# A change to a kernel

A Trainium2 kernel in raw Bass. Each change is traced through the code before it is run; then its result is given, and at the end why.

## The inputs

From the reference program:

~~~python
kernel_name = 'mk_vit_tower_d1_tok_img512_r4_bef040'
~~~

The reference program's inputs, by name, type and shape:

~~~text
x: float32 [128, 3, 224, 224]
L0_tok_W: float32 [128, 2352]
L0_tok_b: float32 [128]
L0_tok_class_token: float32 [1, 128]
L0_tok_pos_embed: float32 [65, 128]
L0_attn_W_ih: float32 [512, 128]
L0_attn_W_hh: float32 [512, 128]
L0_attn_b_ih: float32 [512]
L0_attn_b_hh: float32 [512]
L0_ffn_router_w: float32 [16, 128]
L0_ffn_router_b: float32 [16]
L0_ffn_w1: float32 [16, 512, 128]
L0_ffn_b1: float32 [16, 512]
L0_ffn_w2: float32 [16, 128, 512]
L0_ffn_b2: float32 [16, 128]
~~~

## The kernel

This version passes the check below. Parts that the changes do not touch are left out, as marked.

~~~python
from contextlib import ExitStack
import numpy as np
import concourse.bass as bass
from concourse import mybir
P = 128
B, C, IMG, GRID, HID = 128, 3, 224, 8, 128
PATCH = IMG // GRID
IN_D = C * PATCH * PATCH
T = GRID * GRID + 1
KC = IN_D // P
KREST = IN_D - KC * P
KBIAS = 64
KS = 9
E, FF = 16, 512
FC = FF // P
TOKENS = T * B
HALVES = 2
ROWS = HALVES * P
CAP = TOKENS + ROWS
TILES_B = (2 * TOKENS - E) // ROWS + E
# ... lines 21 to 31 stand in the diff
PACK, SEND = 7, 14
NO_TOKEN = 1 << 20
CT = 5
C_ID, C_TRI, C_ONE, C_IOTA, C_EBASE, C_TOK, C_BSC, C_POW, C_J = np.cumsum([0, P, P, P, U * E, E, T, 4, 1]).tolist()
C_END = C_J + TILES_B
def constants():
    c = np.zeros((P, C_END), np.float32)
    c[:, C_ID:C_TRI] = np.eye(P)
    c[:, C_TRI:C_ONE] = np.triu(np.ones((P, P)), 1)
# ... lines 41 to 47 stand in the diff
    return c
class At:
    def __init__(self, reg, at, width):
        self.reg, self.at, self.width = reg, at, width
    def __add__(self, k):
        return At(self.reg, self.at + k, self.width)
    def __sub__(self, k):
        return self + -k
    def within(self, low, high):
        return self.reg is not None or low <= self.at <= high
    def val(self):
        return self.at if self.reg is None else self.reg * self.width + self.at
    def mod(self, m):
        assert self.width % m == 0 or self.reg is None
        return self.at % m
    def div(self, m):
        assert self.width % m == 0 or self.reg is None
        return self.at // m if self.reg is None else self.reg * (self.width // m) + self.at // m
def tower(nc, x, w, w_rest, cls, pos, w_ih, w_hh, b_ih, b_hh, rw, rb, we, b1, b2, const, out):
    F32, F16, I32 = mybir.dt.float32, mybir.dt.float16, mybir.dt.int32
    ALU, ACT, AX = mybir.AluOpType, mybir.ActivationFunctionType, mybir.AxisListType
    ctx = ExitStack()
    with ctx:
        def sb(name, shape, dt=F32):
            return ctx.enter_context(nc.sbuf_tensor(name, shape, dt))
        def sem(name):
            return ctx.enter_context(nc.semaphore(name))
        sent = nc.dram_tensor("sent", [E * CAP + ROWS, ROW], F32, kind="Internal").ap()
        back = nc.dram_tensor("back", [2 * TOKENS, HID], F32, kind="Internal").ap()
        cst = sb("cst", [P, C_END])
        ident16 = sb("ident16", [P, P], F16)
        tri16 = sb("tri16", [P, P], F16)
        ones16 = sb("ones16", [P, P], F16)
# ... lines 81 to 88 left out
        wih = sb("wih", [HID, 4, HID])
        whh = sb("whh", [HID, 4, HID])
        lbias = sb("lbias", [HID, 3, 4])
        rws = sb("rws", [HID, E])
        rbs = sb("rbs", [P, U, E])
        ex_hi = sb("ex_hi", [P, E, 2, FF], F16)
        ex_lo = sb("ex_lo", [P, E, 2, FF], F16)
        ex_raw = sb("ex_raw", [P, 4, PIECE])
        b1s = sb("b1s", [P, E * FC])
        b2r = sb("b2r", [P, 4, HID])
        h0 = sb("h0", [P, 4, HID])
        stats = sb("stats", [P, 2, 6])
        mv = sb("mv", [P, 2, 2])
# ... lines 102 to 108 stand in the diff
        cb = sb("cb", [HID, B])
        tc = sb("tc", [HID, B])
        h2 = sb("h2", [HID, 2, B])
        h1 = sb("h1", [P, T, HID])
        yn = sb("yn", [P, NY, HID])
        ynT = sb("ynT", [HID, 2, B])
        pay = sb("pay", [P, NY, ROW])
        lg = sb("lg", [P, U, E])
        pr = sb("pr", [P, U, E])
        pr2 = sb("pr2", [P, U, E])
        cand = sb("cand", [P, U, E])
        oh = sb("oh", [P, 2, U, E])
        mask16 = sb("mask16", [P, U, E], F16)
# ... lines 122 to 128 stand in the diff
        slot_own = sb("slot_own", [P, 2, U], I32)
        tabs = sb("tabs", [P, 12, E])
        tabi = sb("tabi", [1, 2, TILES_B], I32)
        padi = sb("padi", [1, E], I32)
        pad = sb("pad", [P, HALVES, ROW])
# ... lines 134 to 138 left out
        xt = [part(HALVES * ROW).rearrange("p (a w) -> p a w", a=HALVES) for _ in range(4)]
# ... lines 140 to 143 left out
        xTs = [part(ROWS).bitcast(F16) for _ in range(2)]
# ... lines 145 to 149 left out
        bank = [ctx.enter_context(nc.psum_tensor(f"bank{i}", [P, 512], F32)) for i in range(8)]
        ps_tok = bank[0:2]
        ps_gate = bank[2:4]
        ps_T, ps_h, ps_logit, ps_rank = bank[4:8]
        ps_down = bank[0:2]
        ps_in = [b[:, 0:ROWS].bitcast(F16) for b in bank[6:8]]
        def ps_up(n, c):
            b = bank[2 + 2 * n.mod(2) + c // 2]
            return b[:, c % 2 * ROWS:(c % 2 + 1) * ROWS]
        const_in = sem("const_in")
        w_in = sem("w_in")
        ones_in = sem("ones_in")
        setup_act = sem("setup_act")
        setup_dve = sem("setup_dve")
        setup_pool = sem("setup_pool")
        x_in = [sem(f"x_in{i}") for i in range(NX)]
        pos_in = [sem(f"pos_in{i}") for i in range(NPOS)]
# ... lines 167 to 173 stand in the diff
        yn_done = sem("yn_done")
        pay_hi, pay_lo = sem("pay_hi"), sem("pay_lo")
        yT_ps, yT_done = sem("yT_ps"), sem("yT_done")
        logit_ps = sem("logit_ps")
        r_dve, r_exp, r_rank = sem("r_dve"), sem("r_exp"), sem("r_rank")
        slots_done, ids_done, sent_done = sem("slots_done"), sem("ids_done"), sem("sent_done")
        ex_in = [sem(f"ex_in{i}") for i in range(4)]
        ex_hi_done, ex_lo_done = sem("ex_hi_done"), sem("ex_lo_done")
        plan, plan_done = sem("plan"), sem("plan_done")
        pads_sp, pads_act = sem("pads_sp"), sem("pads_act")
        xt_in = [sem(f"xt_in{i}") for i in range(4)]
        b2_in = [sem(f"b2_in{i}") for i in range(4)]
# ... lines 186 to 192 stand in the diff
        out_done = sem("out_done")
        N_CONST = 9
        R_EXP, R_MASK, R = 3, 18, 25
        LAST_SLOT = T - 1 + 6
        def slots(eng, step, width, first, start, high, last):
            bodies = (high + 1 - start) // width
            for n in range(first, start):
                step(At(None, n, width))
            with eng.Fori(0, bodies) as i:
                for n in range(start, start + width):
                    step(At(i, n, width))
            for n in range(start + bodies * width, last + 1):
                step(At(None, n, width))
        def slots_a(eng, step, start, high, last=LAST_SLOT):
# ... lines 207 to 218 stand in the diff
            there = [k for k, t in ((0, n + 2), (1, n - 1)) if t.within(0, T - 1)]
            return slice(there[0], there[-1] + 1) if there else None
        def normed(n):
            return (n + 3).val()
        def wait_alone(eng, s, v):
            v = v if isinstance(v, int) else eng.snap(v)
            eng.wait_ge(const_in, 16 * N_CONST)
            eng.wait_ge(s, v)
        def rows_of(region, row):
            return region[bass.ds(row, ROWS), :].rearrange("(p a) w -> p a w", a=HALVES)
        def patches_in(eng, t):
            eng.wait_ge(x_in[(t - 1).mod(NX)], ((t - 1).div(NX) + 1) * 32)
        block = ctx.enter_context(nc.Block())
        @block.sync
        def _(sp):
            for dst, src in ((cst[:, :], const),
                             (wih[:, :, :], w_ih), (whh[:, :, :], w_hh), (lbias[:, 0, :], b_ih),
                             (lbias[:, 1, :], b_hh), (rws[:, :], rw),
                             (rbs[:, :, :], rb.partition_broadcast(P)), (h0[:, 3, :], cls.partition_broadcast(P)),
                             (b1s[:, :], b1)):
                sp.dma_start(dst, src).then_inc(const_in, 16)
            def step(n):
                t = n + 6
                if t.within(1, T - 1):
                    if t.reg is None and t.at == 1:
                        sp.wait_ge(setup_dve, 1)
                    if t.reg is not None or t.at > NX:
                        sp.wait_ge(tok_done, (t - NX).val())
                        sp.wait_ge(lo_done, (t - NX).val())
# ... lines 248 to 255 left out
                if t.within(0, T - 1):
                    if t.reg is not None or t.at >= NPOS:
                        through(sp, h0_done, t - NPOS)
                    sp.dma_start(posr[:, t.mod(NPOS), :],
                                 pos[bass.ds(t.val(), 1), :].rearrange("a h -> (a h)").partition_broadcast(P)
                                 ).then_inc(pos_in[t.mod(NPOS)], 16)
                if n.within(0, PIECES - 1):
                    if n.reg is not None or n.at >= 4:
                        through(sp, ex_lo_done, n - 4)
                    sp.dma_start(ex_raw[:, n.mod(4), :], we[:, bass.ds(n.val() * PIECE, PIECE)]
                                 ).then_inc(ex_in[n.mod(4)], 16)
            slots_a(sp, step, 4, T - 7)
            sp.wait_ge(plan_done, 1)
            for e in range(0, E, 2):
                row = sp.value_load(padi[0:1, e:e + 1], min_val=0, max_val=E * CAP - ROWS)
                sp.dma_start(rows_of(sent, row), pad[:, :, :]).then_inc(pads_sp, 16)
            sp.wait_ge(sent_done, 32 * T)
            sp.wait_ge(pads_sp, 16 * E // 2)
            sp.wait_ge(pads_act, 16 * (E // 2 + 1))
            def step_b(n):
                j = n + 3
                if j.within(0, TILES_B - 1):
                    if j.reg is not None or j.at >= 4:
                        through(sp, in_ps, j - 4)
                        through(sp, dst_b, j - 4)
                    row = sp.value_load(tabi[0:1, 1, bass.ds(j.val(), 1)], min_val=0, max_val=E * CAP)
                    sp.dma_start(xt[j.mod(4)], rows_of(sent, row)).then_inc(xt_in[j.mod(4)], 16)
                j = n + 1
                if j.within(0, TILES_B - 1):
                    if j.reg is not None or j.at >= 4:
                        through(sp, y_done, j - 4)
                    e = sp.value_load(tabi[0:1, 0, bass.ds(j.val(), 1)], min_val=0, max_val=E - 1)
                    sp.dma_start(b2r[:, j.mod(4), :],
                                 b2[bass.ds(e, 1), :].rearrange("a h -> (a h)").partition_broadcast(P)
                                 ).then_inc(b2_in[j.mod(4)], 16)
            slots_b(sp, step_b, 3, TILES_B - 4)
            for q in range(4):
                sp.wait_ge(y_out[q], 16 * HALVES * len(range(q, TILES_B, 4)))
            steps = T // CT
            def load(m):
                q = m % NX
                if m >= NX:
# ... lines 298 to 305 stand in the diff
                sp.wait_ge(add_b, (m + 1) * CT)
                sp.dma_start(out[:, m * CT:(m + 1) * CT, :], h1[:, m * CT:(m + 1) * CT, :]).then_inc(out_done, 16)
                if m + NX < steps:
                    load(m + NX)
            sp.wait_ge(out_done, 16 * steps)
        @block.scalar
        def _(act):
# ... lines 313 to 315 left out
            act.activation(whi[:, :, :], ws[:, 0:KS, :], ACT.Copy, scale=W_SCALE)
            act.activation(ws[:, KS:KC, :], ws[:, KS:KC, :], ACT.Copy, scale=W_SCALE)
            act.activation(ws[0:KBIAS + 1, KC, :], ws[0:KBIAS + 1, KC, :], ACT.Copy,
                           scale=W_SCALE).then_inc(setup_act, 1)
            act.wait_ge(const_in, 16 * N_CONST)
# ... lines 321 to 334 stand in the diff
                    through(act, yT_ps, t)
                    if t.reg is not None or t.at >= 2:
                        through(act, logit_ps, t - 2)
                    act.activation(ynT[:, t.mod(2), :], ps_T[:, P:2 * P], ACT.Copy).then_inc(yT_done, 1)
                t = n + 4
                split = t.within(1, T - 1)
                if split:
                    q, r = (t - 1).mod(NX), (t - 1).mod(2)
                    patches_in(act, t)
                    if t.reg is not None or t.at > 2:
                        act.wait_ge(tok_done, (t - 2).val())
                    act.activation(xhi[r][:, 0:KS // 2, :], xraw[q][:, 0:KS // 2, :], ACT.Copy)
                if n.within(0, T - 1):
                    through(act, c_done, n)
                    act.activation(tc[:, :], c2[:, :], ACT.Tanh, scale=0.5).then_inc(tc_done, 1)
                at = group_at(n)
                if at:
                    g, t0, m = at
                    act.wait_ge(r_dve, g.val() * R + R_EXP)
                    act.activation(pr[:, 0:m, :], lg[:, 0:m, :], ACT.Exp).then_inc(r_exp, 1)
                if split:
                    act.activation(xhi[r][:, KS // 2:KS, :], xraw[q][:, KS // 2:KS, :], ACT.Copy).then_inc(hi_done, 1)
                t = n + 2
                if t.within(0, T - 1):
# ... lines 359 to 372 stand in the diff
                row = act.value_load(padi[0:1, e:e + 1], min_val=0, max_val=E * CAP - ROWS)
                act.dma_start(rows_of(sent, row), pad[:, :, :]).then_inc(pads_act, 16)
            def step_b(n):
                j = n + 1
                if j.within(0, TILES_B - 1):
                    through(act, in_ps, j)
                    if j.reg is not None or j.at >= 2:
                        through(act, up_ps, j - 2)
                    act.activation(xTs[j.mod(2)], ps_in[j.mod(2)], ACT.Copy).then_inc(in_done, 1)
                if n.within(0, TILES_B - 1):
                    e = act.value_load(tabi[0:1, 0, bass.ds(n.val(), 1)], min_val=0, max_val=E - 1)
# ... lines 384 to 386 left out
                    for c in range(FC):
                        last = act.activation(hf[n.mod(2)][:, c * ROWS:(c + 1) * ROWS], ps_up(n, c), ACT.Gelu,
                                              bias=b1s[:, bass.ds(e * FC + c, 1)], scale=1.0 / E_SCALE)
                    last.then_inc(gelu_done, 1)
            slots_b(act, step_b, 2, TILES_B - 2)
        @block.vector
        def _(dve):
# ... lines 394 to 397 left out
            dve.memset(c2[:, :], 0.0).then_inc(setup_dve, 1)
            dve.memset(slot[:, :, :], 0)
            dve.memset(h2[:, 1, :], 0.0)
            dve.wait_ge(setup_act, 1)
            dve.scalar_tensor_tensor(wlo[:, :, :].rearrange("p a b -> p (a b)"),
                                     ws[:, 0:KS, :].rearrange("p a b -> p (a b)"), W_SCALE,
                                     whi[:, :, :].rearrange("p a b -> p (a b)"), ALU.mult,
# ... lines 405 to 418 stand in the diff
                    src0 = h0[:, t0.mod(4), :]
                    dve.wait_ge(pos_in[t0.mod(NPOS)], (t0.div(NPOS) + 1) * 16)
                    if t0.reg is None and t0.at == 0:
                        dve.tensor_tensor(src0, h0[:, 3, :], posr[:, 0, :], ALU.mult).then_inc(h0_done, 1)
                    else:
                        dve.wait_ge(tok_done, t0.val())
                        dve.scalar_tensor_tensor(src0, ps_tok[t0.mod(2)][:, 0:HID], 1.0 / W_SCALE,
                                                 posr[:, t0.mod(NPOS), :], ALU.mult, ALU.mult).then_inc(h0_done, 1)
                if post:
                    through(dve, h_ps, t1)
                    src1 = h1[:, bass.ds(t1.val(), 1), :].rearrange("p a h -> p (a h)")
                    dve.scalar_tensor_tensor(src1, ps_h[:, 0:P], 0.5, h0[:, t1.mod(4), :], ALU.mult,
                                             ALU.add).then_inc(h1_done, 1)
                if pre:
                    wait_alone(dve, h0_done, (t0 + 1).val())
# ... lines 434 to 437 left out
                if pre:
                    wait_alone(dve, st1, (t0 + 1).val())
# ... lines 440 to 444 left out
                if both:
                    ins.then_inc(moments, 1)
                    dve.wait_ge(moments, normed(n))
                    dve.tensor_scalar(veps[:, both], mv[:, both, 1], EPS, None, ALU.add).then_inc(veps_done, 1)
                if n.within(0, T - 1):
                    through(dve, gates_done, n)
                    dve.scalar_tensor_tensor(ca[:, :], gate[:, 1, :], 1.0, c2[:, :], ALU.add,
                                             ALU.mult).then_inc(ca_done, 1)
                    dve.scalar_tensor_tensor(cb[:, :], gate[:, 0, :], 1.0, gate[:, 2, :], ALU.add,
                                             ALU.mult).then_inc(cb_done, 1)
                    through(dve, cb_done, n)
                    through(dve, ca_done, n)
                    dve.scalar_tensor_tensor(c2[:, :], ca[:, :], 0.5, cb[:, :], ALU.mult, ALU.add).then_inc(c_done, 1)
# ... lines 458 to 471 left out
                if n.within(0, T - 1):
                    through(dve, tc_done, n)
                    dve.scalar_tensor_tensor(h2[:, n.mod(2), :], gate[:, 3, :], 1.0, tc[:, :], ALU.add,
                                             ALU.mult).then_inc(h_done, 1)
                t = n + 4
                if t.within(1, T - 1):
                    q, r = (t - 1).mod(NX), (t - 1).mod(2)
                    dve.wait_ge(hi_done, t.val())
                    dve.tensor_tensor(xlo[r][:, :, :], xraw[q][:, 0:KS, :], xhi[r][:, :, :],
                                      ALU.subtract).then_inc(lo_done, 1)
                for k, route in enumerate((route_softmax, route_first_mask, route_second_mask, route_slots)):
                    if group_at(n - k):
                        route(*group_at(n - k))
            class Group:
                def __init__(self, g, t0, m, count):
                    self.g, self.m, self.count = g, m, count
                    self.L, self.Q, self.Q2, self.K, self.iota = (
                        a[:, 0:m, :] for a in (lg, pr, pr2, cand, cst[:, C_IOTA:C_EBASE].rearrange(
# ... lines 490 to 496 stand in the diff
                def seen(self):
                    dve.wait_ge(r_dve, self.g.val() * R + self.count)
                def wide(self, row):
                    return row.unsqueeze(2).to_broadcast([P, self.m, E])
                def find(self, k, q):
                    self.by(dve.tensor_reduce(self.most[k], q, AX.X, ALU.max))
                    self.seen()
                    self.by(dve.tensor_tensor(self.L, q, self.wide(self.most[k]), ALU.is_lt))
                    self.seen()
                    self.by(dve.scalar_tensor_tensor(lines(self.K), lines(self.L), float(E), lines(self.iota),
# ... lines 507 to 514 left out
            def route_logits(g, t0, m):
                dve.wait_ge(logit_ps, (t0 + m).val())
                if g.reg is not None or g.at >= 1:
                    dve.wait_ge(r_dve, g.val() * R)
                dve.tensor_tensor(lg[:, 0:m, :], ps_logit[:, 0:m * E].rearrange("p (t e) -> p t e", e=E),
                                  rbs[:, 0:m, :], ALU.add).then_inc(r_dve, 1)
# ... lines 521 to 548 left out
            def route_second_mask(g, t0, m):
                r = Group(g, t0, m, R_EXP + 12)
                r.seen()
                r.mask(1)
                r.by(dve.tensor_tensor(mask16[:, 0:m, :], r.OH[0], r.OH[1], ALU.add))
                assert r.count == R_MASK
            def route_slots(g, t0, m):
                r = Group(g, t0, m, R_MASK)
                dve.wait_ge(r_rank, (g + 1).val())
# ... lines 558 to 564 stand in the diff
                r.by(dve.tensor_reduce(slotf[:, 0, 0:m], r.K, AX.X, ALU.add))
                r.by(dve.tensor_reduce(slotf[:, 1, 0:m], r.Q2, AX.X, ALU.add))
                r.seen()
                if g.reg is not None or g.at >= 1:
                    dve.wait_ge(ids_done, g.val())
                r.by(dve.tensor_copy(slot[:, :, 0:m], slotf[:, :, 0:m]))
                assert r.count == R
            slots_a(dve, step, 1 + NY, T - 5)
            done = [0]
            def by(ins):
                ins.then_inc(plan, 1)
# ... lines 576 to 582 stand in the diff
            seen()
            by(dve.memset(pad[:, :, HID:HID + 1].bitcast(I32), NO_TOKEN))
            whole = [tabs[:, k, :].bitcast(I32) for k in (1, 2)]
            by(dve.tensor_scalar(whole[0], tabs[:, 0, :], float(ROWS - 1), None, ALU.add))
            seen()
            by(dve.tensor_scalar(whole[1], whole[0], ROWS.bit_length() - 1, ROWS.bit_length() - 1, ALU.logical_shift_right, ALU.logical_shift_left))
            seen()
            by(dve.tensor_copy(tabs[:, 3, :], whole[1]))
# ... lines 591 to 616 left out
            dve.tensor_scalar(tabi[:, 1, :], tabj[0:1, 1, :], float(E * CAP), None, ALU.min).then_inc(plan_done, 1)
            def step_b(n):
                if n.within(0, TILES_B - 1):
                    q = n.mod(4)
                    dve.wait_ge(xt_in[q], (n.div(4) + 1) * 16)
                    if n.reg is not None or n.at >= 4:
                        dve.wait_ge(y_out[q], n.div(4) * 16 * HALVES)
                    dve.tensor_scalar(dsto[q], xt[q][:, :, HID + 1], tabj[:, 0, bass.ds(n.val(), 1)],
                                      float(TOKENS), ALU.not_equal, ALU.mult).then_inc(dst_a, 1)
                j = n - 2
                if j.within(0, TILES_B - 1):
                    q = j.mod(4)
                    through(dve, down_ps, j)
                    dve.wait_ge(b2_in[q], (j.div(4) + 1) * 16)
                    dve.scalar_tensor_tensor(yo[q], ps_down[j.mod(2)][:, 0:HALVES * HID].rearrange(
                                                 "p (a h) -> p a h", a=HALVES), 1.0 / E_SCALE,
                                             b2r[:, q, :].unsqueeze(1).to_broadcast([P, HALVES, HID]), ALU.mult,
                                             ALU.add).then_inc(y_done, 1)
                if n.within(0, TILES_B - 1):
# ... lines 636 to 640 left out
                    dve.tensor_tensor(hlo[n.mod(4)], hf[n.mod(2)], hhi[n.mod(4)], ALU.subtract).then_inc(hlo_done, 1)
            slots_b(dve, step_b, 6, TILES_B - 1)
            for m in range(T // CT):
                q = m % NX
                dve.wait_ge(bk_in[q], 32 * (m // NX + 1))
                for k, s in ((0, add_a), (1, add_b)):
                    for i in range(CT):
                        t = m * CT + i
                        if k == 1:
                            dve.wait_ge(add_a, t + 1)
                        dve.scalar_tensor_tensor(h1[:, t, :], bk[q][:, k * CT + i, :], gates[:, k, t:t + 1],
                                                 h1[:, t, :], ALU.mult, ALU.add).then_inc(s, 1)
        @block.gpsimd
        def _(pool):
            pool.wait_ge(const_in, 16 * N_CONST)
            def step(n):
# ... lines 657 to 666 stand in the diff
                            pool.wait_ge(sent_done, sent_t.val() * 32)
                both = norms(n)
                if both:
                    pool.wait_ge(veps_done, normed(n))
                    pool.tensor_tensor(rstd[:, both], veps[:, both],
                                       cst[:, C_POW:C_POW + 1].to_broadcast([P, both.stop - both.start]),
                                       ALU.pow).then_inc(rstd_done, 1)
# ... lines 674 to 690 stand in the diff
                    flat_hi = ex_hi[:, :, :, :].rearrange("p e m f -> p (e m f)")
                    flat_lo = ex_lo[:, :, :, :].rearrange("p e m f -> p (e m f)")
                    here = bass.ds(piece.val() * PIECE, PIECE)
                    pool.tensor_tensor(flat_lo[:, here], ex_raw[:, piece.mod(4), :], flat_hi[:, here],
                                       ALU.subtract).then_inc(ex_lo_done, 1)
                if sends:
                    for k in range(2):
                        pool.indirect_dma_start(
# ... lines 699 to 711 stand in the diff
                j = n - 2
                sends = j.within(0, TILES_B - 1)
                if sends:
                    through(pool, dst_b, j)
                    through(pool, y_done, j)
                if n.within(0, TILES_B - 1):
                    through(pool, dst_a, n)
                    q = n.mod(4)
                    pool.tensor_tensor(dsti[q], dsto[q], xt[q][:, :, HID].bitcast(I32), ALU.add).then_inc(dst_b, 1)
                if sends:
                    q = j.mod(4)
                    for k in range(HALVES):
                        pool.indirect_dma_start(back, bass.IndirectOffsetOnAxis(ap=dsti[q][:, k:k + 1], axis=0),
                                                yo[q][:, k, :], None, bounds_check=2 * TOKENS - 1,
                                                oob_is_err=False).then_inc(y_out[q], 16)
            pool.wait_ge(plan_done, 1)
            slots_b(pool, step_b, 6, TILES_B - 1)
# ... lines 729 to 735 stand in the diff
                for c in range(a, b):
                    if c < KS:
                        parts = [(l[r][:, c, :], w_[:, c, :]) for l, w_ in ((xhi, whi), (xhi, wlo), (xlo, whi))]
                    else:
                        rows = slice(0, P if c < KC else KBIAS + 1)
                        parts = [(xraw[q][rows, c, :], ws[rows, c, :])]
                    for k, (l, w_) in enumerate(parts):
                        last = pe.matmul(bank_of, l, w_, start=(c == KS and k == 0), stop=(c == KS - 1 and k == 2))
                return last
            def step(n):
                if n.within(0, T - 1):
                    if n.reg is not None or n.at >= 1:
                        through(pe, h_done, n - 1)
                    for g in range(4):
                        last = pe.matmul(ps_gate[n.mod(2)][:, g * B:(g + 1) * B], whh[:, g, :],
                                         h2[:, (n - 1).mod(2), :], start=False, stop=True, skip_group_check=True)
                    last.then_inc(gates_ps, 1)
                t = n - 1
                if t.within(0, T - 1):
                    through(pe, h_done, t)
                    if t.reg is not None or t.at >= 1:
                        through(pe, h1_done, t - 1)
                    pe.transpose(ps_h[:, 0:P], h2[:, t.mod(2), :], ident).then_inc(h_ps, 1)
                t = n - 2
# ... lines 760 to 789 stand in the diff
                if proj:
                    patches_in(pe, t)
                    if t.reg is not None or t.at > 2:
                        through(pe, h0_done, t - 2)
# ... lines 794 to 798 left out
                if t.within(0, T - 1):
                    through(pe, xn_done, t)
                    if t.reg is not None or t.at >= 4:
                        through(pe, yT_done, t - 4)
                    pe.transpose(ps_T[:, 0:P], xn[:, t.mod(2), :], ident).then_inc(xT_ps, 1)
# ... lines 804 to 816 stand in the diff
            pe.wait_ge(plan_done, 1)
            pe.wait_ge(ex_lo_done, PIECES)
            pe.wait_ge(gates_done, T)
            pe.wait_ge(yT_done, T)
            expert = [pe.alloc_register(f"expert{i}") for i in range(4)]
            def step_b(n):
# ... lines 823 to 854 stand in the diff
                            for a in range(HALVES):
                                h = h_[j.mod(4)][:, c * ROWS + a * P:c * ROWS + (a + 1) * P]
                                last = pe.matmul(ps_down[j.mod(2)][:, a * HID:(a + 1) * HID], h, w2,
# ... lines 858 to 863 stand in the diff
    from concourse.bass_utils import run_bass_kernel_spmd as run
    a = {k: np.asarray(v) for k, v in inputs.items()}
    def whole(v):
        return np.ascontiguousarray(v)
    x = a["x"].reshape(B, C, GRID, PATCH, GRID, PATCH).transpose(2, 4, 1, 3, 5, 0)
    w = a["L0_tok_W"].T
    w1 = a["L0_ffn_w1"].transpose(2, 0, 1)
    w2 = a["L0_ffn_w2"].reshape(E, HID, FC, P).transpose(3, 0, 2, 1)
    arrays = {
        "x": whole(x).reshape((T - 1) * IN_D, B),
# ... lines 874 to 896 left out
~~~

## The check

Each version is built for the chip and then run in the instruction-level simulator with its race detector on. The run must end, and the outputs must be finite and agree with the reference within bounds. A version can fail by a data race, a semaphore race, a deadlock, NaN or inf, wrong values, a read of memory that it has not written, or a refusal by the build. The simulator fills memory that was never written with NaN and refuses most reads of bytes that still belong to an earlier tile. The race detector takes semaphore waits and drains, with what follows from them, as order. Queue order serves between TensorE's matmuls and transposes, except in the row-tile case below; on another engine it does not order a compute instruction's write after an earlier compute instruction's read, whatever the distance. It also counts as data races, when nothing orders them, two engines on one PSUM bank and 32-partition quadrant, reads included; two matmuls from different row tiles of one tiling mode into one bank and quadrant; and two Pool instructions in which different Q7 cores both read or both write the same 16 partitions, the cores being counted from each operand's start partition. A wait on an engine's compute instruction covers its earlier compute instructions. Most reads of SBUF or PSUM bytes last written under another tensor's name are refused, padding included.

## Change 1, to the kernel above

~~~diff
--- before.py
+++ after.py
@@ -21,11 +21,14 @@
 ROW = HID + 2
 EPS = 1e-5
 W_SCALE = 1024.0
+G_SCALE = 256.0
 E_SCALE = 256.0
 PIECE = 256
 PIECES = E * 2 * FF // PIECE
 U = 8
-UB = 4
+U_END = 4
+GROUPS = 1 + (T - 1 - 2 * U_END) // U + 2
+UB = 8
 NX = 4
 NPOS = 4
 NY = 8
@@ -41,7 +44,7 @@
     c[:, C_ONE:C_IOTA] = 1.0
     c[:, C_IOTA:C_EBASE] = np.tile(np.arange(E), U)
     c[:, C_EBASE:C_TOK] = np.arange(E) * CAP
-    c[:, C_TOK:C_BSC] = np.arange(P)[:, None] + P * np.arange(T)
+    c[:, C_TOK:C_BSC] = T * np.arange(P)[:, None] + np.arange(T)
     c[:, C_POW] = -0.5
     c[:, C_BSC:C_POW] = [0.5, 0.5, 1.0, 0.5]
     c[:, C_J:] = ROWS * np.arange(TILES_B)
@@ -102,7 +105,10 @@
         veps = sb("veps", [P, 2])
         rstd = sb("rstd", [P, 2])
         xn = sb("xn", [P, 2, HID])
-        xnT = sb("xnT", [HID, 2, B])
+        xT_hi = sb("xT_hi", [HID, 2, B], F16)
+        xT_lo = sb("xT_lo", [HID, 2, B], F16)
+        wih_hi = sb("wih_hi", [HID, 4, HID], F16)
+        wih_lo = sb("wih_lo", [HID, 4, HID], F16)
         gate = sb("gate", [HID, 4, B])
         c2 = sb("c2", [HID, B])
         ca = sb("ca", [HID, B])
@@ -122,7 +128,7 @@
         rank = sb("rank", [P, U, E])
         red = sb("red", [P, 8, U])
         gates = sb("gates", [P, 2, T])
-        first = sb("first", [P, T])
+        tag = sb("tag", [P, T, 2])
         count = sb("count", [P, E])
         slotf = sb("slotf", [P, 2, U])
         slot = sb("slot", [P, 2, U], I32)
@@ -167,7 +173,7 @@
         hi_done, lo_done, tok_done = sem("hi_done"), sem("lo_done"), sem("tok_done")
         h0_done, xn_done = sem("h0_done"), sem("xn_done")
         st1, st2, moments, veps_done, rstd_done = (sem(s) for s in ("st1", "st2", "moments", "veps_done", "rstd_done"))
-        xT_ps, xT_done = sem("xT_ps"), sem("xT_done")
+        xT_ps, xT_hi_done, xT_lo_done = sem("xT_ps"), sem("xT_hi_done"), sem("xT_lo_done")
         gates_ps, gates_done = sem("gates_ps"), sem("gates_done")
         ca_done, cb_done, c_done, tc_done, h_done = sem("ca_done"), sem("cb_done"), sem("c_done"), sem("tc_done"), sem("h_done")
         h_ps, h1_done = sem("h_ps"), sem("h1_done")
@@ -186,7 +192,7 @@
         in_ps, in_done = sem("in_ps"), sem("in_done")
         up_ps, gelu_done, hhi_done, hlo_done = sem("up_ps"), sem("gelu_done"), sem("hhi_done"), sem("hlo_done")
         down_ps, y_done = sem("down_ps"), sem("y_done")
-        dst_p, dst_a, dst_b = sem("dst_p"), sem("dst_a"), sem("dst_b")
+        tagged, dst_a, dst_b = sem("tagged"), sem("dst_a"), sem("dst_b")
         y_out = [sem(f"y_out{i}") for i in range(4)]
         bk_in = [sem(f"bk_in{i}") for i in range(NX)]
         add_a, add_b = sem("add_a"), sem("add_b")
@@ -207,12 +213,23 @@
             slots(eng, step, U, -5, start, high, last)
         def slots_b(eng, step, start, high):
             slots(eng, step, UB, -3, start, high, TILES_B + 2)
+        END = GROUPS - 2
+        T_END = T - 2 * U_END
         def group_at(n):
             if n.reg is None and n.at == 3:
                 return At(None, 0, 1), At(None, 0, U), 1
+            if n.reg is None and n.at in (T_END + U_END + 2, T - 1 + 3):
+                k = (n.at - 3) // U_END - (T_END - 1) // U_END - 1
+                return At(None, END + k, 1), At(None, T_END + k * U_END, U), U_END
             if n.at % U == 3 and n.at >= 11:
                 return At(n.reg, n.at // U, 1), n - 10, U
             return None
+        def place(t):
+            if t.reg is None and t.at == 0:
+                return At(None, 0, 1), 0
+            if t.reg is None and t.at >= T_END:
+                return At(None, END + (t.at - T_END) // U_END, 1), (t.at - T_END) % U_END
+            return At(t.reg, (t.at - 1) // U + 1, 1), (t.at - 1) % U
         def through(eng, s, t):
             eng.wait_ge(s, (t + 1).val())
         def norms(n):
@@ -298,8 +315,8 @@
                     sp.wait_ge(add_b, (m - NX + 1) * CT)
                 for k in range(2):
                     sp.dma_start(bk[q][:, k * CT:(k + 1) * CT, :],
-                                 back[k * TOKENS + m * CT * P:k * TOKENS + (m + 1) * CT * P, :].rearrange(
-                                     "(t b) h -> b t h", b=P)).then_inc(bk_in[q], 16)
+                                 back[k * TOKENS:(k + 1) * TOKENS, :].rearrange("(b t) h -> b t h", t=T)
+                                 [:, m * CT:(m + 1) * CT, :]).then_inc(bk_in[q], 16)
             for m in range(NX):
                 load(m)
             for m in range(steps):
@@ -321,14 +338,16 @@
             act.activation(ident16[:, :], cst[:, C_ID:C_TRI], ACT.Copy)
             act.activation(tri16[:, :], cst[:, C_TRI:C_ONE], ACT.Copy)
             act.activation(ones16[:, :], cst[:, C_ONE:C_IOTA], ACT.Copy)
-            act.activation(whh[:, :, :], whh[:, :, :], ACT.Copy, scale=0.5).then_inc(setup_act, 1)
-            act.wait_ge(setup_dve, 4)
+            act.activation(whh[:, :, :], whh[:, :, :], ACT.Copy, scale=0.5 * G_SCALE)
+            act.activation(wih_hi[:, :, :], wih[:, :, :], ACT.Copy, scale=G_SCALE).then_inc(setup_act, 1)
+            act.wait_ge(setup_dve, 5)
             def step(n):
                 if n.within(0, T - 1):
                     through(act, gates_ps, n)
                     for g in range(4):
                         last = act.activation(gate[:, g, :], ps_gate[n.mod(2)][:, g * B:(g + 1) * B], ACT.Tanh,
-                                              bias=lbias[:, 2, g:g + 1], scale=1.0 if g == 2 else 0.5)
+                                              bias=lbias[:, 2, g:g + 1],
+                                              scale=(1.0 if g == 2 else 0.5) / G_SCALE)
                     last.then_inc(gates_done, 1)
                 t = n - 2
                 if t.within(0, T - 1):
@@ -359,14 +378,22 @@
                     through(act, xT_ps, t)
                     if t.reg is not None or t.at >= 2:
                         through(act, gates_ps, t - 2)
-                    act.activation(xnT[:, t.mod(2), :], ps_T[:, 0:P], ACT.Copy).then_inc(xT_done, 1)
+                    act.activation(xT_hi[:, t.mod(2), :], ps_T[:, 0:P], ACT.Copy).then_inc(xT_hi_done, 1)
+                t = n - PACK
+                if t.within(0, T - 1):
+                    if t.reg is not None or t.at >= NY:
+                        act.wait_ge(sent_done, (t - NY + 1).val() * 32)
+                    through(act, yn_done, t)
+                    act.activation(pay[:, t.mod(NY), 0:HID].bitcast(F16)[:, 0:HID], yn[:, t.mod(NY), :],
+                                   ACT.Copy).then_inc(pay_hi, 1)
                 if n.within(0, PIECES - 1):
                     act.wait_ge(ex_in[n.mod(4)], (n.div(4) + 1) * 16)
                     piece = ex_raw[:, n.mod(4), :]
                     flat_hi = ex_hi[:, :, :, :].rearrange("p e m f -> p (e m f)")
                     act.activation(flat_hi[:, bass.ds(n.val() * PIECE, PIECE)], piece, ACT.Copy, scale=E_SCALE)
                     act.activation(piece, piece, ACT.Copy, scale=E_SCALE).then_inc(ex_hi_done, 1)
-            slots_a(act, step, 5, T - 5)
+            slots_a(act, step, 1 + U + PACK, T - 5, T - 1 + PACK)
+            act.activation(tc[:, 0:1], tc[:, 0:1], ACT.Gelu)
             act.wait_ge(plan_done, 1)
             act.dma_start(rows_of(sent, E * CAP), pad[:, :, :]).then_inc(pads_act, 16)
             for e in range(1, E, 2):
@@ -405,14 +432,25 @@
                                      ALU.subtract).then_inc(setup_dve, 1)
             dve.wait_ge(const_in, 16 * N_CONST)
             dve.tensor_copy(count[:, :], cst[:, C_EBASE:C_TOK])
+            dve.tensor_copy(tag[:, :, 0].bitcast(I32), cst[:, C_TOK:C_BSC])
             dve.tensor_tensor(lbias[:, 2, :], lbias[:, 0, :], lbias[:, 1, :], ALU.add).then_inc(setup_dve, 1)
             dve.wait_ge(setup_dve, 3)
             dve.tensor_tensor(lbias[:, 2, :], lbias[:, 2, :], cst[:, C_BSC:C_POW], ALU.mult).then_inc(setup_dve, 1)
+            dve.wait_ge(setup_act, 2)
+            dve.scalar_tensor_tensor(wih_lo[:, :, :].rearrange("p a b -> p (a b)"),
+                                     wih[:, :, :].rearrange("p a b -> p (a b)"), G_SCALE,
+                                     wih_hi[:, :, :].rearrange("p a b -> p (a b)"), ALU.mult,
+                                     ALU.subtract).then_inc(setup_dve, 1)
             def scaled(t, k, src, dst, s_out):
                 dve.tensor_scalar(dst, src, mv[:, k, 0:1], rstd[:, k:k + 1], ALU.subtract, ALU.mult).then_inc(s_out, 1)
             def step(n):
                 if group_at(n):
                     route_logits(*group_at(n))
+                t = n + 1
+                if t.within(0, T - 1):
+                    through(dve, xT_hi_done, t)
+                    dve.tensor_tensor(xT_lo[:, t.mod(2), :], ps_T[:, 0:P], xT_hi[:, t.mod(2), :],
+                                      ALU.subtract).then_inc(xT_lo_done, 1)
                 t0, t1 = n + 2, n - 1
                 pre, post = t0.within(0, T - 1), t1.within(0, T - 1)
                 if pre:
@@ -490,7 +528,7 @@
                             "p (t e) -> p t e", e=E)))
                     self.OH = [oh[:, k, 0:m, :] for k in range(2)]
                     self.most = [gates[:, k, bass.ds(t0.val(), m)] for k in range(2)]
-                    self.which = (first[:, bass.ds(t0.val(), m)], red[:, 3, 0:m])
+                    self.which = (tag[:, bass.ds(t0.val(), m), 1], red[:, 3, 0:m])
                 def by(self, ins):
                     ins.then_inc(r_dve, 1)
                     self.count += 1
@@ -558,7 +596,7 @@
                 r.by(dve.tensor_tensor(rank[:, 0:m, :], ps_rank[:, 0:m * E].rearrange("p (t e) -> p t e", e=E),
                                        count[:, :].unsqueeze(1).to_broadcast([P, m, E]), ALU.add))
                 r.seen()
-                r.by(dve.tensor_tensor(count[:, :], count[:, :], ps_rank[:, P:P + E], ALU.add))
+                r.by(dve.tensor_tensor(count[:, :], count[:, :], ps_rank[:, m * E:(m + 1) * E], ALU.add))
                 r.by(dve.tensor_tensor(r.K, rank[:, 0:m, :], r.OH[0], ALU.mult))
                 r.by(dve.tensor_tensor(r.Q2, rank[:, 0:m, :], r.OH[1], ALU.mult))
                 r.seen()
@@ -576,7 +614,7 @@
                 done[0] += 1
             def seen():
                 dve.wait_ge(plan, done[0])
-            dve.wait_ge(r_dve, R * (1 + (T - 1) // U))
+            dve.wait_ge(r_dve, R * GROUPS)
             by(dve.tensor_copy(padi[:, :], count[0:1, :]))
             by(dve.tensor_tensor(tabs[:, 0, :], count[:, :], cst[:, C_EBASE:C_TOK], ALU.subtract))
             by(dve.memset(pad[:, :, :], 0.0))
@@ -657,10 +695,7 @@
                 sent_t = n - SEND
                 sends = sent_t.within(0, T - 1)
                 if sends:
-                    if sent_t.reg is None and sent_t.at == 0:
-                        g, col = At(None, 0, 1), 0
-                    else:
-                        g, col = At(sent_t.reg, (sent_t.at - 1) // U + 1, 1), (sent_t.at - 1) % U
+                    g, col = place(sent_t)
                     if col == 0:
                         pool.wait_ge(r_dve, (g.val() + 1) * R)
                         if sent_t.reg is not None or sent_t.at >= 1:
@@ -674,17 +709,12 @@
                 if sends:
                     if col == 0:
                         pool.tensor_copy(slot_own[:, :, :], slot[:, :, :]).then_inc(ids_done, 1)
-                    pool.tensor_copy(pay[:, sent_t.mod(NY), HID + 1:HID + 2],
-                                     first[:, bass.ds(sent_t.val(), 1)]).then_inc(dst_p, 1)
+                    pool.tensor_copy(pay[:, sent_t.mod(NY), HID:ROW].bitcast(I32),
+                                     tag[:, bass.ds(sent_t.val(), 1), :].rearrange("p a w -> p (a w)").bitcast(I32)
+                                     ).then_inc(tagged, 1)
                     pool.wait_ge(ids_done, (g + 1).val())
-                    through(pool, dst_p, sent_t)
+                    through(pool, tagged, sent_t)
                     through(pool, pay_lo, sent_t)
-                t = n - PACK
-                packs = t.within(0, T - 1)
-                if packs:
-                    through(pool, yn_done, t)
-                    if t.reg is not None or t.at >= NY:
-                        pool.wait_ge(sent_done, (t - NY + 1).val() * 32)
                 piece = n - 1
                 if piece.within(0, PIECES - 1):
                     through(pool, ex_hi_done, piece)
@@ -699,13 +729,11 @@
                             sent, bass.IndirectOffsetOnAxis(ap=slot_own[:, k, col:col + 1], axis=0),
                             pay[:, sent_t.mod(NY), :], None, bounds_check=E * CAP - 1, oob_is_err=False
                         ).then_inc(sent_done, 16)
-                if packs:
-                    q = t.mod(NY)
-                    halves = pay[:, q, 0:HID].bitcast(F16)
-                    pool.tensor_copy(halves[:, 0:HID], yn[:, q, :]).then_inc(pay_hi, 1)
-                    pool.tensor_copy(pay[:, q, HID:HID + 1].bitcast(I32), cst[:, bass.ds(t.val() + C_TOK, 1)])
+                t = n - PACK
+                if t.within(0, T - 1):
+                    halves = pay[:, t.mod(NY), 0:HID].bitcast(F16)
                     through(pool, pay_hi, t)
-                    pool.tensor_tensor(halves[:, HID:2 * HID], yn[:, q, :], halves[:, 0:HID],
+                    pool.tensor_tensor(halves[:, HID:2 * HID], yn[:, t.mod(NY), :], halves[:, 0:HID],
                                        ALU.subtract).then_inc(pay_lo, 1)
             slots_a(pool, step, SEND + 1, PIECES - 1, T - 1 + SEND)
             def step_b(n):
@@ -729,7 +757,7 @@
         @block.tensor
         def _(pe):
             pe.wait_ge(setup_act, 2)
-            pe.wait_ge(setup_dve, 4)
+            pe.wait_ge(setup_dve, 5)
             ident = cst[:, C_ID:C_TRI]
             def project(t, a, b):
                 bank_of, q, r = ps_tok[t.mod(2)][:, 0:HID], (t - 1).mod(NX), (t - 1).mod(2)
@@ -760,30 +788,28 @@
                 if t.within(0, T - 1):
                     through(pe, yn_done, t)
                     if (t + 3).within(0, T - 1):
-                        through(pe, xT_done, t + 3)
+                        through(pe, xT_lo_done, t + 3)
                     if t.reg is not None or t.at >= 1:
                         through(pe, yT_done, t - 1)
                     pe.transpose(ps_T[:, P:2 * P], yn[:, t.mod(NY), :], ident).then_inc(yT_ps, 1)
                 t = n + 1
                 if t.within(0, T - 1):
-                    through(pe, xT_done, t)
+                    through(pe, xT_lo_done, t)
                     if t.reg is not None or t.at >= 2:
                         through(pe, gates_done, t - 2)
                     for g in range(4):
-                        pe.matmul(ps_gate[t.mod(2)][:, g * B:(g + 1) * B], wih[:, g, :], xnT[:, t.mod(2), :],
-                                  start=(g == 0), stop=False, skip_group_check=True)
+                        for k, (w_, r) in enumerate(((wih_hi, xT_hi), (wih_hi, xT_lo), (wih_lo, xT_hi))):
+                            pe.matmul(ps_gate[t.mod(2)][:, g * B:(g + 1) * B], w_[:, g, :], r[:, t.mod(2), :],
+                                      start=(g == 0 and k == 0), stop=False, skip_group_check=True)
                 at = group_at(n - 3)
                 if at:
                     g, t0, m = at
                     pe.wait_ge(r_dve, g.val() * R + R_MASK)
                     pe.matmul(ps_rank[:, 0:m * E], tri16[:, :], mask16[:, 0:m, :], start=True, stop=False,
                               skip_group_check=True)
-                    for k in range(1, m):
-                        pe.matmul(ps_rank[:, k * E:m * E], ones16[:, :], mask16[:, 0:m - k, :], start=False,
-                                  stop=False, skip_group_check=True)
-                    for k in range(m):
-                        last = pe.matmul(ps_rank[:, P:P + E], ones16[:, :], mask16[:, k, :], start=False,
-                                         stop=True, skip_group_check=True)
+                    for k in range(1, m + 1):
+                        last = pe.matmul(ps_rank[:, k * E:(m + 1) * E], ones16[:, :], mask16[:, 0:m + 1 - k, :],
+                                         start=False, stop=(k == m), skip_group_check=True)
                     last.then_inc(r_rank, 1)
                 t = n + 3
                 proj = t.within(1, T - 1)
@@ -804,13 +830,9 @@
                 t = n - 2
                 if t.within(0, T - 1):
                     through(pe, yT_done, t)
-                    if t.reg is None and t.at == 0:
-                        col = 0
-                    else:
-                        col = (t.at - 1) % U
-                        if col == 0:
-                            g = At(t.reg, (t.at - 1) // U, 1)
-                            pe.wait_ge(r_dve, g.val() * R + 1)
+                    g, col = place(t)
+                    if col == 0 and t.at > 0:
+                        pe.wait_ge(r_dve, (g - 1).val() * R + 1)
                     pe.matmul(ps_logit[:, col * E:(col + 1) * E], ynT[:, t.mod(2), :], rws[:, :], start=True,
                               stop=True).then_inc(logit_ps, 1)
             slots_a(pe, step, 7, T - 4)
@@ -823,32 +845,16 @@
                 j = n + 1
                 if j.within(0, TILES_B - 1):
                     pe.wait_ge(xt_in[j.mod(4)], (j.div(4) + 1) * 16)
-                    if j.reg is not None or j.at >= 2:
-                        through(pe, in_done, j - 2)
                     for a in range(HALVES):
                         parts = xt[j.mod(4)][:, a, 0:HID].bitcast(F16)
                         for k in range(2):
                             last = pe.transpose(ps_in[j.mod(2)][:, k * ROWS + a * P:k * ROWS + (a + 1) * P],
                                                 parts[:, k * P:(k + 1) * P], ident16[:, :])
                     last.then_inc(in_ps, 1)
-                if n.within(0, TILES_B - 1):
-                    pe.reg_load(expert[n.mod(4)], tabi[0:1, 0, bass.ds(n.val(), 1)])
-                    e = pe.snap(expert[n.mod(4)], min_val=0, max_val=E - 1)
-                    through(pe, in_done, n)
-                    if n.reg is not None or n.at >= 2:
-                        through(pe, gelu_done, n - 2)
-                    x_hi, x_lo = xTs[n.mod(2)][:, 0:ROWS], xTs[n.mod(2)][:, ROWS:2 * ROWS]
-                    for c in range(FC):
-                        for k, (w_, r) in enumerate(((ex_hi, x_hi), (ex_hi, x_lo), (ex_lo, x_hi))):
-                            w1 = w_[:, bass.ds(e, 1), 0, c * P:(c + 1) * P].rearrange("p a f -> p (a f)")
-                            last = pe.matmul(ps_up(n, c), w1, r, start=(k == 0), stop=(k == 2))
-                    last.then_inc(up_ps, 1)
                 j = n - 2
                 if j.within(0, TILES_B - 1):
                     e = pe.snap(expert[j.mod(4)], min_val=0, max_val=E - 1)
                     through(pe, hlo_done, j)
-                    if j.reg is not None or j.at >= 2:
-                        through(pe, y_done, j - 2)
                     for c in range(FC):
                         for k, (h_, w_) in enumerate(((hhi, ex_hi), (hlo, ex_hi), (hhi, ex_lo))):
                             w2 = w_[:, bass.ds(e, 1), 1, c * HID:(c + 1) * HID].rearrange("p a f -> p (a f)")
@@ -858,6 +864,16 @@
                                                  start=(c == 0 and k == 0 and a == 0), stop=(c == FC - 1 and k == 2),
                                                  skip_group_check=True)
                     last.then_inc(down_ps, 1)
+                if n.within(0, TILES_B - 1):
+                    pe.reg_load(expert[n.mod(4)], tabi[0:1, 0, bass.ds(n.val(), 1)])
+                    e = pe.snap(expert[n.mod(4)], min_val=0, max_val=E - 1)
+                    through(pe, in_done, n)
+                    x_hi, x_lo = xTs[n.mod(2)][:, 0:ROWS], xTs[n.mod(2)][:, ROWS:2 * ROWS]
+                    for c in range(FC):
+                        for k, (w_, r) in enumerate(((ex_hi, x_hi), (ex_hi, x_lo), (ex_lo, x_hi))):
+                            w1 = w_[:, bass.ds(e, 1), 0, c * P:(c + 1) * P].rearrange("p a f -> p (a f)")
+                            last = pe.matmul(ps_up(n, c), w1, r, start=(k == 0), stop=(k == 2))
+                    last.then_inc(up_ps, 1)
             slots_b(pe, step_b, 4, TILES_B - 2)
 def kernel(**inputs):
     import concourse.bacc as bacc
~~~

### Trace

**Step 1, inventory.**
- Constants: G_SCALE, U_END=4, GROUPS, UB 4→8. C_TOK becomes T*p+t.
- Buffers: xnT becomes fp16 xT_hi/xT_lo, and wih_hi/wih_lo are added. `first` becomes tag [P,T,2].
- Semaphores: xT_done splits into xT_hi_done/xT_lo_done; dst_p becomes tagged.
- group_at and place: two end groups of 4 tokens.
- SP: the `back` load is read as (b t).
- ACT: whh and wih_hi scaling, gate scale, xT_hi. The pay hi pack moves here from Pool, with its sent_done wait. Loop start is 16, last slot 71. A Gelu on tc is added.
- DVE: tag column 0, wih_lo (setup_dve 5), xT_lo from ps_T, count from block m, r_dve total R*GROUPS.
- Pool: place, tag copy, pay_lo only.
- PE: three gate products, merged rank matmuls, place in logits, down before up in step_b with three waits removed.

**Step 2, groups.** T=65, T_END=57, GROUPS=1+56//8+2=10, END=8. Group 0 is token 0, groups 1..7 are tokens 1..56, group 8 is 57..60, group 9 is 61..64. group_at(63): k=15-14-1=0; group_at(67): k=16-14-1=1. Regular n=11 gives g=1, t0=1; n=59 gives g=7, t0=49. DVE routes group 7 in 59..62, group 8 in 63..66, group 9 in 67..70, and LAST_SLOT is 70. The sum 25*10=250 matches the final wait. n=75 is never tested, as the engines using group_at stop at 70 or 71.

**Step 3, loops.** DVE: start 9, high 60, six bodies, 9..56. PE: 7..54. ACT: start 16, high 60, five bodies, 16..55; at 19 it gives g=2, t0=9. Pool: 15..62, sent_t up to 48. No loop trip touches an end group. Logit token 61 waits r_dve 8*25+1, which DVE issues in slot 63 after logit_ps 61 from PE slot 62. No cycle.

**Step 4, rank matmuls.** For m=8, k=1 covers blocks 1..8 with mask 0:8, and k=8 covers block 8 with mask 0:1. Block 8 collects every mask once. The start matmul clears the bank's bits, so the first write to block m overwrites. The width is 144 columns, and `ps_rank[:, m*E:(m+1)*E]` reads the right block for m=1, 4 and 8.

**Step 5, xT split.** Could DVE's ps_T read collide? DVE waits `xT_hi_done` for t, so ACT has finished its read. PE's yT transpose of t waits `through(pe, xT_lo_done, t + 3)`, and ACT's yT copy follows that transpose. Overwriting xT_lo[t%2] follows gates_ps(t-2) through ACT's wait before xT_hi. For t=62..64 the wait is absent, but xT_lo(64) was already required at t=61. Both gate operands are fp16, the scales of hi, lo and whh are all G_SCALE, and tanh divides by it.

**Step 6, setup.** setup_act reaches 2 after wih_hi. DVE waits for it before wih_lo, which is setup_dve 5; PE and ACT wait 5. ACT reaches that wait after its own increment, so there is no cycle.

**Step 7, tag and ids.** Column 0 takes ids up to 8319. Column 1 takes small float indices, whose bit patterns have few mantissa bits, so they survive even an fp32 path. Rows T*b+t match `"(b t) h -> b t h"`.

**Step 8, step_b order.** Removed waits: in_done(j-2)=in_done(n-1) was met by the up block of slot n-1. gelu_done(n-2) is implied by hlo_done(n-2), now waited first. y_done(n-4) precedes hlo(n-2) on DVE, issued in the same slot earlier, and a wait on a compute instruction covers that engine's earlier compute instructions. All three close.

**Step 9, Gelu on tc.** It touches tc after slot 71's yn_done(64), which follows h_done(64), DVE's last read of tc. Ordered.

**Step 10, the moved sent_done wait.** ACT in slot n, t=n-7, runs `act.wait_ge(sent_done, (t - NY + 1).val() * 32)`, value (n-14)*32, meaning sends 0..n-15 are complete. Previously Pool made this wait ahead of its slot-n sends, so only n-14 tokens had been issued and the value was the whole issued total. Can Pool now issue token n-14 before ACT's wait is met? Take n=16: ACT packs token 9 into pay slot 1 and waits 64, for tokens 0 and 1. Pool slot 16 sends token 2, col 1, whose two DMAs can add 32 more.

**Step 11, what holds token 2 back.** The Pool waits ahead of it are veps_done, `tagged`, ids_done, `through(pool, pay_lo, sent_t)` (token 2, packed in slot 9) and `through(pool, ex_hi_done, piece)` for piece 15, which ACT issues in slot 15. `pool.wait_ge(sent_done, sent_t.val() * 32)` stands under `if col == 0`, so it acts for token 1 and not for token 2. pay_hi of ACT slot 16 is waited only after the send. DVE's veps_done of slot 16 precedes its waits on ACT's slot-16 gates and hi. In the printed lines nothing orders token 2's send after ACT's wait.

**Step 12, consequence.** Token 1's two DMAs and token 2's two can be in flight on one semaphore. After token 0's 32, the remaining 32 can come from token 2's first DMA plus one of token 1's, or from partial engine increments. The Trainium skill's DMA page says that the 16 engines finish independently, that two DMAs in flight on one semaphore can satisfy a wait before the first has landed, and that sharing a queue does not order completion. So different increments can meet the wait at 64. ACT could then write `pay[:, 1, 0:HID]` while token 1's DMA reads it, a data hazard behind the same cause. It recurs for cols 1..7 of each group. The other printed mid-stream DMA waits (x_in, pos_in, ex_in, xt_in, b2_in, y_out, bk_in) use one semaphore per slot.

**Step 13, deadlock.** ACT slot n needs Pool slot n-1; Pool slot n-1 needs ACT only up to n-1. There is no cycle.

**Step 14, weighing.** Arithmetic, groups, banks and removed waits hold up. The one fault is the sent_done wait moved to ACT: its value no longer equals all that can have been issued. A detector judging by semaphore order should report the ambiguous wait, with the pay overwrite as a second reading. The forecast is a semaphore race; doubt remains over whether the detector treats DMAs of one Pool queue as completing in order.

Verdict before the run: it fails with a semaphore race (chance of passing: 27 in 100).

### Result

The version failed with a semaphore race.

~~~text
SemaphoreRace: Activation (I-1628) waits for semaphore $147 sent_done >= 64, which can be met by Pool (I-4992) (incremented it to 48), Pool (I-4995) (incremented it to 64) and also by Pool (I-5030) (incremented it to 80), Pool (I-5033) (incremented it to 96): on hardware the wait may pass after either.
~~~

## Trying a fix

Steps 10 to 12 found this: Activation waits `sent_done` >= 64, Pool's increments to 48 and 64 are token 1's sends, those to 80 and 96 token 2's. Pool must see every earlier send land before issuing any token's, so its wait leaves `if col == 0`.

~~~diff
--- before.py
+++ after.py
@@ -699,6 +699,6 @@
                     if col == 0:
                         pool.wait_ge(r_dve, (g.val() + 1) * R)
-                        if sent_t.reg is not None or sent_t.at >= 1:
-                            pool.wait_ge(sent_done, sent_t.val() * 32)
+                    if sent_t.reg is not None or sent_t.at >= 1:
+                        pool.wait_ge(sent_done, sent_t.val() * 32)
                 both = norms(n)
                 if both:
~~~

Before token k is sent, Pool has seen 32*k, the whole issued total, so token k's increments are ordered after all that Activation's wait for 32*k counts. Activation's pack stays where the change put it. The added waits need only sends already issued, so no cycle appears, and no count changes. The risk left is a fault hidden behind this one, in the end groups or in `step_b`; the printed orders there appear to close. Chance of passing: 87 in 100.

The patched version passed the check.

The run confirms the cause and that the added waits cause no deadlock; the patched version was not run on a chip. It cures the fault and keeps the pack on Activation, but gives up overlap between successive tokens' sends. "before issuing any token's" is too wide: Activation's last wait counts sends 0 to 56, so that wait asks for no added Pool wait at tokens 58 to 64; token 61, col 0 of group 9, still needs the wait that it had, since Pool rewrites `slot_own` there, which the earlier sends read. One semaphore per `pay` slot would be another place to mend.

## Why change 1 failed

An increment that a wait did not count is safe when it is ordered after that wait, or after the increments that the wait counted. In the passing kernel Pool made the wait itself, ahead of its slot-n sends, which gave that order. The Trainium skill's DMA page gives the ground: 16 engines finish independently. On a chip ACT could then overwrite `pay` slot 1 while token 1's DMA still reads it (not run).

The trace in hindsight. The forecast was right, by the right cause. Steps 10 to 12 decided it, and the patched version bears them out: with Pool's wait outside `if col == 0`, the check passes.

Step 12 is false in "It recurs for cols 1..7 of each group". ACT's waits end at slot 71, where Pool sends token 57, col 0 of group 8. The hazard is cols 1..7 of groups 1 to 7, tokens 2..8 up to 50..56; group 0 has one column, and cols 1..3 of groups 8 and 9 are not reached.

The result settles step 14's doubt: with no wait between them, same-queue DMAs' increments on one semaphore are not taken as landing in order. The overwrite of `pay` was not reported. Step 13 is incomplete: ACT slot n also needs Pool's slot-n `rstd`, since ACT waits xT_ps for token n+2, whose `veps` and `rstd` are made in slot n. Pool issues that `rstd` before its slot-n sends and before its wait on ACT's slot-n pay_hi, so there is still no cycle. Step 9 leans partly on left-out lines for h2's path to `yn_done`. Step 5 is inexact in that whh is scaled by `0.5 * G_SCALE`, not G_SCALE; the 0.5 stood there before the change, so the common factor is still G_SCALE.

To carry over. When a wait on a shared DMA semaphore moves from the issuing engine to another, check whether the issuer can start the next DMA before that wait passes; if it can, and nothing else orders that DMA after the increments counted, the count no longer says which DMA has landed.
